# A change to a kernel

A Trainium2 kernel in Tile. Each change is traced through the code before it is run; then its result is given, and at the end why.

## The kernel

This version passes the check below.

~~~python
import math
from contextlib import ExitStack
import concourse.bass as bass
import concourse.tile as tile
from concourse import mybir
from concourse.bass import ts
from concourse.masks import make_identity
from concourse._compat import with_exitstack
F32 = mybir.dt.float32
I32 = mybir.dt.int32
AF = mybir.ActivationFunctionType
ALU = mybir.AluOpType
AX = mybir.AxisListType
@with_exitstack
def kernel_body(
    ctx: ExitStack,
    tc: tile.TileContext,
    x: bass.AP,
    wq: bass.AP,
    wk: bass.AP,
    vo: bass.AP,
    qweights: bass.AP,
    scales: bass.AP,
    biases: bass.AP,
    lora_a: bass.AP,
    lora_b: bass.AP,
    ln_gamma: bass.AP,
    ln_beta: bass.AP,
    out: bass.AP,
):
    nc = tc.nc
    B, T, D = x.shape
    H, R, _ = wq.shape
    NL = qweights.shape[0]
    NB = NL // 2
    NG = scales.shape[2]
    GROUP = D // NG
    LR = lora_a.shape[1]
    P = 128
    NC = T // P
    Q4 = P // 32
    EPS = 1e-5
    HP = H // 2
    HALF = 8.0
    PERIOD = 2 * HALF
    assert 2 * R == P and H % 2 == 0
    assert D == P and T == NC * P == 512
    const = ctx.enter_context(tc.tile_pool(name="const", bufs=1))
    work = ctx.enter_context(tc.tile_pool(name="work", bufs=3))
    small = ctx.enter_context(tc.tile_pool(name="small", bufs=8))
    psum = ctx.enter_context(tc.tile_pool(name="psum", bufs=1, space=bass.MemoryType.PSUM))
    def bank(name, tag="proj"):
        return psum.tile([P, NC, P], F32, tag=tag, name=name, bufs=1)
    ident = const.tile([P, P], F32, name="ident")
    make_identity(nc, ident)
    mhalf = const.tile([P, NC], F32, name="mhalf")
    nc.gpsimd.memset(mhalf, -0.5)
    vecs = const.tile([P, D], F32, name="vecs")
    nc.gpsimd.memset(vecs, 0.0)
    dummy = const.tile([P, 4], F32, name="dummy")
    nc.gpsimd.memset(dummy, 0.0)
    xs = [const.tile([P, NC, D], F32, name=f"x{b}") for b in range(B)]
    def load_x(b):
        nc.sync.dma_start(out=xs[b], in_=x[b].rearrange("(p c) d -> p c d", c=NC))
    q_i = const.tile([P, NL, D], I32, name="q_i")
    qk_sb = work.tile([P, 2, HP, D], F32, tag="eT", name="qk_sb", bufs=2)
    q_sb, k_sb = qk_sb[:, 0, :, :], qk_sb[:, 1, :, :]
    sc = const.tile([P, NL, NG], F32, name="sc")
    la = const.tile([LR, NL, D], F32, name="la")
    lb = const.tile([P, NL, LR], F32, name="lb")
    bias_bc = const.tile([P, NB, D], F32, name="bias_bc")
    vo_sb = const.tile([P, H, D], F32, name="vo_sb")
    groups = [(0, 2), (2, NL)]
    def load_q(l0, l1):
        nc.scalar.dma_start(
            out=q_i[:, l0:l1, :], in_=qweights.rearrange("l o d -> o l d")[:, l0:l1, :]
        )
    load_x(0)
    nc.scalar.dma_start(out=sc, in_=scales.rearrange("l o g -> o l g"))
    load_q(*groups[0])
    nc.sync.dma_start(out=lb, in_=lora_b.rearrange("l o r -> o l r"))
    nc.sync.dma_start(out=la, in_=lora_a.rearrange("l r d -> r l d"))
    load_q(*groups[1])
    nc.sync.dma_start(out=vecs[0:NL, :], in_=biases)
    nc.sync.dma_start(out=vecs[NL : NL + NB, :], in_=ln_gamma)
    nc.sync.dma_start(out=vecs[NL + NB : NL + 2 * NB, :], in_=ln_beta)
    nc.sync.dma_start(out=q_sb, in_=wq.rearrange("(g two) r d -> (two r) g d", two=2))
    nc.sync.dma_start(out=k_sb, in_=wk.rearrange("(g two) r d -> (two r) g d", two=2))
    nc.scalar.dma_start(
        out=bias_bc,
        in_=biases.rearrange("(k two) d -> two k d", two=2)[0].partition_broadcast(P),
    )
    load_x(1)
    load_x(2)
    nc.sync.dma_start(out=vo_sb, in_=vo.rearrange("h d e -> d h e"))
    for b in range(3, B):
        load_x(b)
    tasks = []
    def at(t, fn, *args):
        tasks.append((t, len(tasks), fn, args))
    def run_tasks():
        for _, _, fn, args in sorted(tasks, key=lambda x: x[:2]):
            fn(*args)
        tasks.clear()
    block = nc.cur_bb.bb.instructions
    begin = len(block)
    def table(fn):
        nc.scalar.activation(dummy[:, 0:1], dummy[:, 1:2], fn)
    warm = {}
    def busy(n):
        for _ in range(n):
            nc.tensor.transpose(warm["p"], ident, ident)
    def idle_bank(tag):
        if tag == "scores":
            p = psum.tile([P, 2, T], F32, tag=tag, name=f"warm_{tag}", bufs=2)
            warm["p"] = p[:, 0, :P]
        else:
            warm["p"] = bank(f"warm_{tag}", tag)[:, 0, :]
    cols = const.tile([P, NL + 2 * NB], F32, name="cols")
    ncol = NL + 2 * NB
    beta_at = NL + NB
    def columns():
        pt = bank("pt_cols", "f1")
        nc.tensor.transpose(pt[:, 0, :ncol], vecs[:ncol, :], ident[:ncol, :ncol])
        nc.scalar.copy(cols, pt[:, 0, :ncol])
    w = const.tile([P, NL, NG, GROUP], F32, name="w")
    wf = w.rearrange("p l g k -> p l (g k)")
    lbT = const.tile([LR, NL, P], F32, name="lbT")
    wT = const.tile([P, NL, P], F32, name="wT")
    class Weights:
        def __init__(self, l0, l1):
            self.l0, self.l1, self.n = l0, l1, l1 - l0
        def dequantized(self):
            l = slice(self.l0, self.l1)
            nc.vector.tensor_scalar(wf[:, l, :], q_i[:, l, :], 1.0 / 7.5, -1.0, ALU.mult, ALU.add)
            nc.vector.tensor_tensor(
                w[:, l], w[:, l],
                sc[:, l, :].unsqueeze(3).to_broadcast([P, self.n, NG, GROUP]), ALU.mult,
            )
        def lora_turn(self):
            self.pt = pt = bank(f"pt_lb{self.l0}", "proj")
            for l in range(self.n):
                nc.tensor.transpose(pt[:LR, l, :], lb[:, self.l0 + l, :], ident)
        def lora_keep(self):
            nc.vector.tensor_copy(lbT[:, self.l0 : self.l1, :], self.pt[:LR, : self.n, :])
        def lora(self):
            self.pl = bank(f"pl{self.l0}", "proj")
            for l in range(self.n):
                nc.tensor.matmul(
                    self.pl[:, l, :], lhsT=lbT[:, self.l0 + l, :], rhs=la[:, self.l0 + l, :],
                    start=True, stop=True,
                )
        def add(self):
            l = slice(self.l0, self.l1)
            nc.vector.tensor_tensor(wf[:, l, :], wf[:, l, :], self.pl[:, : self.n, :], ALU.add)
        def turn(self):
            pt = bank(f"pt_w{self.l0}", "proj")
            for l in range(self.n):
                nc.tensor.transpose(pt[:, l, :], wf[:, self.l0 + l, :], ident)
            nc.scalar.copy(wT[:, self.l0 : self.l1, :], pt[:, : self.n, :])
    qT_w = const.tile([P, HP, P], F32, name="qT_w")
    kT_w = const.tile([P, HP, P], F32, name="kT_w")
    def projection_weights(src, dst, g0, scale, nm, t, t_keep):
        def turn():
            pt = bank(f"pt_{nm}{g0}", "proj")
            for j in range(NC):
                nc.tensor.transpose(pt[:, j, :], src[:, g0 + j, :], ident)
            at_keep.append(pt)
        at_keep = []
        at(t, turn)
        at(t_keep, lambda: nc.scalar.mul(dst[:, g0 : g0 + NC, :], at_keep[0], scale))
    def transposed(src, name, tag):
        n = src.shape[1]
        p = bank(name, tag)
        for c in range(n):
            nc.tensor.transpose(p[:, c, :], src[:, c, :], ident)
        return p[:, :n, :]
    class Norm:
        def __init__(self, src, name, tag):
            self.src, self.name, self.tag = src, name, tag
        def stats(self):
            n = self.n = self.src.shape[1]
            st = small.tile([P, NC, 6], F32, tag="st", name=f"st_{self.name}")
            self.mv = small.tile([P, NC, 2], F32, tag="mv", name=f"mv_{self.name}")
            for c in range(n):
                nc.vector.bn_stats(out=st[:, c, :], in_=self.src[:, c, :])
            for c in range(n):
                nc.vector.bn_aggr(out=self.mv[:, c, :], in_=st[:, c, :])
        def root(self):
            n = self.n
            self.rstd = rstd = small.tile([P, NC], F32, tag="rstd", name=f"rstd_{self.name}")
            nc.gpsimd.tensor_scalar(rstd[:, :n], self.mv[:, :n, 1], EPS, None, ALU.add)
            nc.gpsimd.tensor_tensor(rstd[:, :n], rstd[:, :n], mhalf[:, :n], ALU.pow)
        def scale(self):
            z = work.tile([P, NC, D], F32, tag="z", name=f"z_{self.name}")
            for c in range(self.n):
                nc.vector.tensor_scalar(
                    z[:, c, :], self.src[:, c, :], self.mv[:, c, 0:1],
                    self.rstd[:, c : c + 1],
                    ALU.subtract, ALU.mult,
                )
            self.z = z[:, : self.n, :]
        def turn(self):
            self.p = transposed(self.z, f"p_{self.name}", self.tag)
    hTs = {}
    class Block:
        def __init__(self, f, k, b, tag):
            self.k, self.b, self.tag, self.name = k, b, tag, f"{f}_{k}_{b}"
        def first(self):
            self.py = bank(f"py{self.name}", self.tag)
            for c in range(NC):
                nc.tensor.matmul(
                    self.py[:, c, :], lhsT=hTs[self.b][:, c, :], rhs=wT[:, 2 * self.k, :],
                    start=True, stop=True,
                )
        def biased(self):
            y = work.tile([P, NC, D], F32, tag="y", name=f"y{self.name}")
            nc.vector.tensor_tensor(
                y, self.py, bias_bc[:, self.k, :].unsqueeze(1).to_broadcast([P, NC, D]), ALU.add
            )
            self.norm = Norm(y, self.name, self.tag)
            self.norm.stats()
        def root(self):
            self.norm.root()
        def scale(self):
            self.norm.scale()
        def turn(self):
            self.norm.turn()
        def gelu(self):
            k = self.k
            self.aT = work.tile([P, NC, P], F32, tag="aT", name=f"aT{self.name}")
            nc.scalar.activation(
                self.aT, self.norm.p, AF.Gelu,
                bias=cols[:, beta_at + k : beta_at + k + 1],
                scale=cols[:, NL + k : NL + k + 1],
            )
        def second(self):
            self.po = bank(f"po{self.name}", self.tag)
            nc.tensor.matmul(
                self.po, lhsT=wT[:, 2 * self.k + 1, :], rhs=self.aT, start=True, stop=True
            )
        def add(self):
            i = 2 * self.k + 1
            nc.vector.scalar_tensor_tensor(
                hTs[self.b], self.po, cols[:, i : i + 1], hTs[self.b], ALU.add, ALU.add
            )
    def ffn_start(n, f, b):
        hTs[b] = work.tile([P, NC, P], F32, tag="hT", name=f"hT{f}_{b}", bufs=4)
        nc.scalar.copy(hTs[b], n.p)
    def ffn_add(f, b, tag):
        ph = transposed(hTs[b], f"ph{f}_{b}", tag)
        nc.vector.scalar_tensor_tensor(xs[b], ph, 0.5, xs[b], ALU.mult, ALU.add)
        if f == 1:
            store(b)
    class Part:
        def __init__(self, f, b, c0, c1, tag):
            self.b, self.c = b, slice(c0, c1)
            self.n, self.tag, self.name = c1 - c0, tag, f"{f}_{b}_{c0}"
        def norm(self, src, kind):
            self.nm = Norm(src, f"{kind}{self.name}", self.tag)
            self.nm.stats()
        def root(self):
            self.nm.root()
        def scale(self):
            self.nm.scale()
        def turn(self):
            self.nm.turn()
        def start(self):
            h = work.tile([P, NC, P], F32, tag="hT", name=f"hT{self.name}", bufs=4)
            self.hT = h[:, : self.n, :]
            nc.scalar.copy(self.hT, self.nm.p)
        def bias(self, k):
            h = psum.tile([P, 2, T], F32, tag="scores", name=f"py{k}_{self.name}", bufs=2)
            self.py = h[:, 0, : self.n * D].rearrange("p (c d) -> p c d", c=self.n)
            nc.tensor.matmul(
                self.py, lhsT=ident[:, 2 * k : 2 * k + 1].to_broadcast([P, P]),
                rhs=vecs.unsqueeze(1).to_broadcast([P, self.n, D]),
                start=True, stop=False,
            )
        def first(self, k):
            for c in range(self.n):
                nc.tensor.matmul(
                    self.py[:, c, :], lhsT=self.hT[:, c, :], rhs=wT[:, 2 * k, :],
                    start=False, stop=c == self.n - 1,
                )
        def block_norm(self, k):
            self.norm(self.py, f"b{k}_")
        def gelu(self, k):
            a = work.tile([P, NC, P], F32, tag="aT", name=f"aT{k}_{self.name}")
            self.aT = a[:, : self.n, :]
            nc.scalar.activation(
                self.aT, self.nm.p, AF.Gelu,
                bias=cols[:, beta_at + k : beta_at + k + 1],
                scale=cols[:, NL + k : NL + k + 1],
            )
        def second(self, k):
            self.po = bank(f"po{k}_{self.name}", self.tag)[:, : self.n, :]
            nc.tensor.matmul(
                self.po, lhsT=wT[:, 2 * k + 1, :], rhs=self.aT, start=True, stop=True
            )
        def add(self, k):
            i = 2 * k + 1
            nc.vector.scalar_tensor_tensor(
                self.hT, self.po, cols[:, i : i + 1], self.hT, ALU.add, ALU.add
            )
        def end(self):
            self.ph = transposed(self.hT, f"ph{self.name}", self.tag)
        def sum(self):
            x = xs[self.b][:, self.c, :]
            nc.vector.scalar_tensor_tensor(x, self.ph, 0.5, x, ALU.mult, ALU.add)
    def lay_parts(f, b, times, t_block, lag, idle, then):
        HB, LAG = 5.5, 2.55
        for i in range(2):
            m = Part(f, b, 2 * i, 2 * i + 2, f"f{i}")
            for t, fn in zip(times[i], (
                lambda m=m: (m.norm(xs[b][:, m.c, :], "n"), m.root()), m.scale, m.turn, m.start,
                lambda m=m: m.bias(0),
            )):
                at(t, fn)
            for k in range(NB):
                t = t_block + HB * k + (0, lag if k == 0 else LAG)[i]
                at(t, m.first, k)
                at(t + 0.6, m.block_norm, k)
                at(t + 1.3, m.root)
                at(t + 2.5, m.scale)
                at(t + 3.0, m.turn)
                at(t + 3.6, m.gelu, k)
                at(t + 4.25, m.second, k)
                if k + 1 < NB:
                    at(t + 4.3, m.bias, k + 1)
                at(t + 5.0, m.add, k)
                if i == 0:
                    for dt, n in ((0.6, 3), (2.0, 2), (3.4, idle[k]), (4.9, 2)):
                        at(t + dt, busy, n)
            t = t_block + HB * NB + LAG * i
            at(t, m.end)
            at(t + 0.4, m.sum)
            then(m, t)
    gelu_halves = set()
    def lay_ffn(units, t0, lead={}):
        for i, unit in enumerate(units):
            if unit is None:
                continue
            f, b = unit
            tag = f"f{i}"
            n = Norm(xs[b], f"n{f}_{b}", tag)
            t = t0 + i * HALF
            for at_n, (fn, *args) in zip(
                lead.get(i) or [t + 6.0] + [t + HALF + dt for dt in (0.5, 2.6, 4.2, 6.5)],
                ((n.stats,), (n.root,), (n.scale,), (n.turn,), (ffn_start, n, f, b)),
            ):
                at(at_n, fn, *args)
            for k in range(NB):
                u = t0 + (2 + 4 * k) * HALF
                t = u + i * HALF
                m = Block(f, k, b, tag)
                gelu_halves.add(round((u + 2 * HALF) / HALF))
                at(t + 2.3, m.first)
                at(t + 6.0, m.biased)
                at(t + HALF + 0.5, m.root)
                at(u + 2 * HALF + 2.6, m.scale)
                at(u + 2 * HALF + 4.2 + i, m.turn)
                at(u + 2 * HALF + 6.5, m.gelu)
                at(u + 3 * HALF + 3.2 + i, m.second)
                at(u + 3 * HALF + 6.0, m.add)
            at(t0 + (2 + 4 * NB) * HALF + 2.3 + 1.9 * i, ffn_add, f, b, tag)
    xTs, accs = {}, {}
    def lay_attn_input(b, t):
        n = Norm(xs[b], f"an{b}", "f0")
        def keep():
            xTs[b] = work.tile([P, NC, P], F32, tag="xT", name=f"axT{b}", bufs=2)
            nc.scalar.copy(xTs[b], n.p)
        at(t + 6.0, n.stats)
        at(t + HALF + 0.5, n.root)
        at(t + HALF + 2.6, n.scale)
        at(t + HALF + 7.0, n.turn)
        at(t + HALF + 7.1, keep)
    class Pair:
        def __init__(self, b, g):
            self.b, self.g, self.name = b, g, f"{b}_{g}"
            self.last = b == B - 1 and g == HP - 1
        def project(self, wt, nm):
            self.pg = bank(f"p{nm}{self.name}")
            nc.tensor.matmul(
                self.pg, lhsT=wt[:, self.g, :], rhs=xTs[self.b], start=True, stop=True
            )
        def keep(self, nm):
            t = work.tile([P, T], F32, tag=nm, name=f"{nm}{self.name}", bufs=2)
            nc.scalar.copy(t, self.pg.rearrange("p c q -> p (c q)"))
            setattr(self, nm, t)
        def project_part(self, wt, nm, i, tag):
            self.pg = bank(f"p{nm}{self.name}_{i}", tag)[:, :2, :]
            nc.tensor.matmul(
                self.pg, lhsT=wt[:, self.g, :], rhs=xTs[self.b][:, 2 * i : 2 * i + 2, :],
                start=True, stop=True,
            )
            if i == 0:
                setattr(self, nm, work.tile(
                    [P, T], F32, tag=nm, name=f"{nm}{self.name}", bufs=2
                ))
            nc.scalar.copy(
                getattr(self, nm)[:, ts(i, T // 2)], self.pg.rearrange("p c q -> p (c q)")
            )
        def values(self, c0):
            if c0 == 0:
                self.v = work.tile(
                    [P, NC, 2, D], F32, tag="v", name=f"v{self.name}", bufs=2
                )
                self.pvs = {}
            self.pv = bank(f"pv{self.name}_{c0}", "f1" if self.last and c0 else "proj")
            self.pvs[c0] = self.pv
            for c in range(2):
                nc.tensor.matmul(
                    self.pv[:, 2 * c : 2 * c + 2, :], lhsT=xTs[self.b][:, c0 + c, :],
                    rhs=vo_sb[:, 2 * self.g : 2 * self.g + 2, :], start=True, stop=True,
                )
        def keep_values(self, c0):
            nc.scalar.copy(
                self.v[:, c0 : c0 + 2, :, :].rearrange("p c h d -> p (c h) d"), self.pvs[c0]
            )
        def scores(self, c):
            if c == 0:
                self.nm = small.tile([P, NC, 2], F32, tag="nm", name=f"nm{self.name}")
                self.den = small.tile([P, NC, 2], F32, tag="den", name=f"den{self.name}")
                self.rden = small.tile([P, NC, 2], F32, tag="rden", name=f"rden{self.name}")
                self.ps, self.e = {}, {}
            ps = psum.tile([P, 2, T], F32, tag="scores", name=f"ps{self.name}_{c}", bufs=2)
            for j in range(2):
                rows = slice(j * R, (j + 1) * R)
                nc.tensor.matmul(
                    ps[:, j, :], lhsT=self.q[rows, ts(c, P)], rhs=self.k[rows, :],
                    start=True, stop=True,
                )
            self.ps[c] = ps
        def maxima(self, c):
            nc.vector.tensor_reduce(self.nm[:, c, :], self.ps[c], AX.X, ALU.max, negate=True)
        def exps(self, c):
            e = work.tile([P, 2, T], F32, tag="e", name=f"e{self.name}_{c}", bufs=4)
            for j in range(2):
                nc.scalar.activation(
                    e[:, j, :], self.ps[c][:, j, :], AF.Exp,
                    bias=self.nm[:, c, j : j + 1], accum_out=self.den[:, c, j : j + 1],
                )
            self.e[c] = e
        def inverse(self, c):
            nc.vector.reciprocal(self.rden[:, c, :], self.den[:, c, :])
        def divide(self, c, j, engine):
            e, r = self.e[c][:, j, :], self.rden[:, c, j : j + 1]
            if engine == "pool":
                nc.gpsimd.tensor_scalar(e, e, r, None, ALU.mult)
            else:
                nc.scalar.activation(e, e, AF.Copy, scale=r)
        def turn(self, c):
            if c == 0:
                self.tr = work.tile(
                    [P, Q4, 2 * NC, NC, 32], F32, tag="tr", name=f"tr{self.name}", bufs=2
                )
            nc.vector.transpose(
                self.tr[:, :, :, c, :],
                self.e[c].rearrange("p h (k j r) -> p j (h k) r", j=Q4, r=32),
            )
        def exchange(self):
            self.eT = work.tile(
                [P, Q4, 2 * NC, P], F32, tag="eT", name=f"eT{self.name}", bufs=2
            )
            for s in range(Q4):
                for i in range(Q4):
                    j = (i + s) % Q4
                    queue = nc.scalar if self.last and i % 2 else nc.sync
                    queue.dma_start(
                        out=self.eT[32 * j : 32 * (j + 1), i, :, :].rearrange("p a q -> p (a q)"),
                        in_=self.tr[32 * i : 32 * (i + 1), j, :, :, :].rearrange(
                            "p a c r -> p (a c r)"
                        ),
                    )
        def attend(self, j, k):
            if self.g == 0 and j == 0 and k == 0:
                accs[self.b] = psum.tile([P, T], F32, tag="acc", name=f"acc{self.b}", bufs=1)
            nc.tensor.matmul(
                accs[self.b], lhsT=self.v[:, k, j, :], rhs=self.eT[:, :, j * NC + k, :],
                start=(self.g == 0 and j == 0 and k == 0),
                stop=(self.g == HP - 1 and j == 1 and k == NC - 1),
            )
    def attn_add(b):
        oT = work.tile([P, NC, P], F32, tag="oT", name=f"oT{b}", bufs=2)
        nc.vector.tensor_copy(
            oT.rearrange("p c (i q) -> p i c q", q=32),
            accs[b].rearrange("p (i c q) -> p i c q", i=Q4, q=32),
        )
        def turn():
            po = transposed(oT, f"pot{b}", "f0")
            nc.vector.tensor_tensor(xs[b], xs[b], po, ALU.add)
        return turn
    def lay_last_sum(b, t, times):
        for i in range(2):
            c = slice(2 * i, 2 * i + 2)
            oT = work.tile([P, NC, P], F32, tag="oT", name=f"oT{b}_{i}", bufs=2)[:, :2, :]
            p = []
            at(t, lambda i=i, c=c, oT=oT: (nc.scalar.copy if i else nc.vector.tensor_copy)(
                oT.rearrange("p c (i q) -> p i c q", q=32),
                accs[b].rearrange("p (i c q) -> p i c q", i=Q4, q=32)[:, :, c, :],
            ))
            at(t + times[i][0], lambda i=i, oT=oT, p=p: p.append(
                transposed(oT, f"pot{b}_{i}", f"f{i}")
            ))
            at(t + times[i][1], lambda c=c, p=p: nc.vector.tensor_tensor(
                xs[b][:, c, :], xs[b][:, c, :], p[0], ALU.add
            ))
    def lay_pair(n, b, g):
        m = Pair(b, g)
        t = n * PERIOD
        if n == 0:
            for i in range(2):
                for (wt, nm), tm, tag in zip(
                    ((kT_w, "k"), (qT_w, "q")), ((-3.6, -3.5), (-1.1, 0.3))[i],
                    (("proj", "f0"), ("proj", "f1"))[i],
                ):
                    at(tm, m.project_part, wt, nm, i, tag)
        else:
            for i, (wt, nm) in enumerate(((qT_w, "q"), (kT_w, "k"))):
                at(t - PERIOD + 2.5 + 2.7 * i, m.project, wt, nm)
                at(t - PERIOD + 3.9 + 2.3 * i, m.keep, nm)
        for c in range(NC):
            h, i = c // 2, c % 2
            u = t + h * HALF
            at(u, m.scores, c)
            at(u + 1.2 + 1.3 * i, m.maxima, c)
            at(u + 2.6 + 1.5 * i, m.exps, c)
            at(u + 4.4 + 1.2 * i, m.inverse, c)
            at(u + 4.5 + 1.2 * i, m.divide, c, 0, "pool")
            shared = "pool" if 2 * n + h in gelu_halves else "act"
            at(u + 5.0 + 0.75 * i, m.divide, c, 1, shared)
            at(u + (HALF + 2.7 if i else 6.9 if n > 1 else HALF + 2.6), m.turn, c)
        at(t + PERIOD + 2.8, m.exchange)
        for i in range(2):
            u = t + PERIOD + HALF
            at(u - HALF + 2.4 if m.last else u + 2.5 + 2.7 * i, m.values, 2 * i)
            at(u - HALF + 2.5 if m.last else u + 3.9 + 2.3 * i, m.keep_values, 2 * i)
        for i in range(2 * NC):
            u = t + 2 * PERIOD + i // NC * HALF
            at(u + (3.0, 3.5, 4.0, 5.0)[i % NC], m.attend, i // NC, i % NC)
        if g == HP - 1 and b < B - 1:
            done = []
            at(t + 3 * PERIOD - 0.1, lambda: done.append(attn_add(b)))
            at(t + 3 * PERIOD + 4.2, lambda: done[0]())
    def store(b):
        nc.sync.dma_start(out=out[b].rearrange("(p c) d -> p c d", c=NC), in_=xs[b])
    T0 = -33.0
    at(T0 + 0.1, table, AF.Gelu)
    at(T0 + 1.4, idle_bank, "acc")
    at(T0 + 1.5, busy, 18)
    at(T0 + 6.0, busy, 4)
    at(T0 + 9.65, columns)
    for (l0, l1), times in zip(groups, (
        (5.4, 5.5, 6.1, 6.55, 7.3, 7.8), (8.3, 9.0, 10.0, 11.4, 12.5, 12.65)
    )):
        m = Weights(l0, l1)
        for t, fn in zip(
            times, (m.dequantized, m.lora_turn, m.lora_keep, m.lora, m.add, m.turn)
        ):
            at(T0 + t, fn)
    for (t, t_keep), (src, dst, g0, scale, nm) in zip((
        (17.55, 18.0), (20.0, 20.4), (23.05, 23.4), (26.0, 26.1)
    ), (
        (q_sb, qT_w, 0, 1.0 / math.sqrt(D), "q"), (k_sb, kT_w, 0, 1.0, "k"),
        (q_sb, qT_w, NC, 1.0 / math.sqrt(D), "q"), (k_sb, kT_w, NC, 1.0, "k"),
    )):
        projection_weights(src, dst, g0, scale, nm, T0 + t, T0 + t_keep)
    def input_part(m, t):
        def keep():
            if m.c.start == 0:
                xTs[m.b] = work.tile([P, NC, P], F32, tag="xT", name=f"axT{m.b}", bufs=2)
            nc.scalar.copy(xTs[m.b][:, m.c, :], m.nm.p)
        at(t + 0.8, m.norm, xs[m.b][:, m.c, :], "an")
        at(t + 1.6, m.root)
        at(t + 2.9, m.scale)
        at(t + 3.6, m.turn)
        at(t + 4.1, keep)
    lay_parts(
        0, 0, [[T0 + t for t in times] for times in (
            (3.7, 6.4, 7.2, 7.6, 7.5), (4.3, 7.7, 8.2, 8.6, 9.6)
        )],
        T0 + 8.7, 2.55, (2, 2, 2), input_part,
    )
    at(T0 + 27.3, table, AF.Exp)
    for t in (26.6, 28.0, 29.9, 30.8):
        at(T0 + t, busy, 6)
    for h in range(4):
        at((h + 1) * HALF - 0.1, busy, 12)
    lay_ffn([(0, 1), (0, 2)], -2 * HALF, {
        0: (-3.3, -2.9, -1.6, 0.5, 0.6), 1: (-1.5, -1.4, 2.6, 4.2, 6.5)
    })
    for b in range(B):
        t = b * HP * PERIOD
        if b + 1 < B:
            lay_attn_input(b + 1, t + (4 if b else 12) * HALF)
        if b:
            halves = [(1, b - 1)]
            if b + 2 < B:
                halves.append((0, b + 2))
            lay_ffn(halves, t + 5 * HALF)
    for n in range(B * HP):
        lay_pair(n, n // HP, n % HP)
    E = (B * HP + 2) * PERIOD
    def store_part(m, t):
        at(t + 0.8, lambda: nc.sync.dma_start(
            out=out[m.b].rearrange("(p c) d -> p c d", c=NC)[:, m.c, :], in_=xs[m.b][:, m.c, :]
        ))
    at(E - 2 * PERIOD + 2.55, idle_bank, "scores")
    at(E - 2 * PERIOD + 2.6, busy, 12)
    lay_last_sum(B - 1, E, ((0.9, 1.4), (1.0, 2.4)))
    lay_parts(
        1, B - 1, [[E + t for t in times] for times in (
            (1.8, 3.7, 4.2, 4.6, 1.5), (2.8, 4.8, 5.3, 5.7, 1.6)
        )],
        E + 5.0, 1.4, (6, 6, 6), store_part,
    )
    at(E + 1.65, idle_bank, "acc")
    at(E + 1.7, busy, 18)
    run_tasks()
    end = len(block)
    before = {}
    for i in list(block)[begin:end]:
        if i.engine in before:
            tc.add_manual_dep(
                i, before[i.engine],
                mybir.DependencyInfo(mybir.DependencyClass.NoSync, mybir.DependencyReason.DATA),
                reason="order of the tasks",
            )
        before[i.engine] = i.name
_INS = [
    "L0_attn_x",
    "L0_attn_Q",
    "L0_attn_K",
    "L0_attn_VO",
    "L0_ffn_qweights",
    "L0_ffn_scales",
    "L0_ffn_biases",
    "L0_ffn_lora_a",
    "L0_ffn_lora_b",
    "L0_ffn_ln_gamma",
    "L0_ffn_ln_beta",
]
def kernel(**inputs):
    import numpy as _np
    import concourse.bacc as _bacc
    import concourse.tile as _tile
    from concourse import mybir as _mybir
    from concourse.bass_utils import run_bass_kernel_spmd as _run
    nc = _bacc.Bacc("TRN2", target_bir_lowering=False, num_devices=1)
    arrays, args = {}, []
    for name in _INS:
        a = _np.ascontiguousarray(inputs[name])
        arrays[f"in_{name}_dram"] = a
        args.append(
            nc.dram_tensor(
                f"in_{name}_dram", a.shape, _mybir.dt.from_np(a.dtype), kind="ExternalInput"
            ).ap()
        )
    shape = inputs["L0_attn_x"].shape
    args.append(nc.dram_tensor("out_0_dram", shape, F32, kind="ExternalOutput").ap())
    with _tile.TileContext(nc) as tc:
        kernel_body(tc, *args)
    r = _run(nc, [arrays], core_ids=[0])
    return r.results[0]["out_0_dram"]
~~~

## The check

Each version is built for the chip and then run in the instruction-level simulator with its race detector on. The run must end, and the outputs must be finite and agree with the reference within bounds. A version can fail by a data race, a semaphore race, a deadlock, NaN or inf, wrong values, a read of memory that it has not written, or a refusal by the build. The simulator fills memory that was never written with NaN and refuses most reads of bytes that still belong to an earlier tile. Tile gives a tile its slot at its first write; tiles of one tag take their slots in the order in which the code first writes them, while other ready work may be reordered; a deadlock over slots is found when the kernel is built. The race detector takes semaphore waits and drains, with what follows from them, as order. Queue order serves between TensorE's matmuls and transposes, except in the row-tile case below; on another engine it does not order a compute instruction's write after an earlier compute instruction's read, whatever the distance. It also counts as data races, when nothing orders them, two engines on one PSUM bank and 32-partition quadrant, reads included; two matmuls from different row tiles of one tiling mode into one bank and quadrant; and two Pool instructions in which different Q7 cores both read or both write the same 16 partitions, the cores being counted from each operand's start partition. A wait on an engine's compute instruction covers its earlier compute instructions. Most reads of SBUF or PSUM bytes last written under another tensor's name are refused, padding included.

## Change 1, to the kernel above

~~~diff
--- before.py
+++ after.py
@@ -41,15 +41,14 @@
     Q4 = P // 32
     EPS = 1e-5
     HP = H // 2
-    HALF = 8.0
-    PERIOD = 2 * HALF
+    SUP = 32.0
     assert 2 * R == P and H % 2 == 0
     assert D == P and T == NC * P == 512
     const = ctx.enter_context(tc.tile_pool(name="const", bufs=1))
     work = ctx.enter_context(tc.tile_pool(name="work", bufs=3))
     small = ctx.enter_context(tc.tile_pool(name="small", bufs=8))
     psum = ctx.enter_context(tc.tile_pool(name="psum", bufs=1, space=bass.MemoryType.PSUM))
-    def bank(name, tag="proj"):
+    def bank(name, tag):
         return psum.tile([P, NC, P], F32, tag=tag, name=name, bufs=1)
     ident = const.tile([P, P], F32, name="ident")
     make_identity(nc, ident)
@@ -120,7 +119,7 @@
     ncol = NL + 2 * NB
     beta_at = NL + NB
     def columns():
-        pt = bank("pt_cols", "f1")
+        pt = bank("pt_cols", "g1")
         nc.tensor.transpose(pt[:, 0, :ncol], vecs[:ncol, :], ident[:ncol, :ncol])
         nc.scalar.copy(cols, pt[:, 0, :ncol])
     w = const.tile([P, NL, NG, GROUP], F32, name="w")
@@ -138,13 +137,13 @@
                 sc[:, l, :].unsqueeze(3).to_broadcast([P, self.n, NG, GROUP]), ALU.mult,
             )
         def lora_turn(self):
-            self.pt = pt = bank(f"pt_lb{self.l0}", "proj")
+            self.pt = pt = bank(f"pt_lb{self.l0}", "acc1")
             for l in range(self.n):
                 nc.tensor.transpose(pt[:LR, l, :], lb[:, self.l0 + l, :], ident)
         def lora_keep(self):
             nc.vector.tensor_copy(lbT[:, self.l0 : self.l1, :], self.pt[:LR, : self.n, :])
         def lora(self):
-            self.pl = bank(f"pl{self.l0}", "proj")
+            self.pl = bank(f"pl{self.l0}", "acc1")
             for l in range(self.n):
                 nc.tensor.matmul(
                     self.pl[:, l, :], lhsT=lbT[:, self.l0 + l, :], rhs=la[:, self.l0 + l, :],
@@ -154,7 +153,7 @@
             l = slice(self.l0, self.l1)
             nc.vector.tensor_tensor(wf[:, l, :], wf[:, l, :], self.pl[:, : self.n, :], ALU.add)
         def turn(self):
-            pt = bank(f"pt_w{self.l0}", "proj")
+            pt = bank(f"pt_w{self.l0}", "acc1")
             for l in range(self.n):
                 nc.tensor.transpose(pt[:, l, :], wf[:, self.l0 + l, :], ident)
             nc.scalar.copy(wT[:, self.l0 : self.l1, :], pt[:, : self.n, :])
@@ -162,7 +161,7 @@
     kT_w = const.tile([P, HP, P], F32, name="kT_w")
     def projection_weights(src, dst, g0, scale, nm, t, t_keep):
         def turn():
-            pt = bank(f"pt_{nm}{g0}", "proj")
+            pt = bank(f"pt_{nm}{g0}", "acc1")
             for j in range(NC):
                 nc.tensor.transpose(pt[:, j, :], src[:, g0 + j, :], ident)
             at_keep.append(pt)
@@ -311,7 +310,7 @@
     def lay_parts(f, b, times, t_block, lag, idle, then):
         HB, LAG = 5.5, 2.55
         for i in range(2):
-            m = Part(f, b, 2 * i, 2 * i + 2, f"f{i}")
+            m = Part(f, b, 2 * i, 2 * i + 2, f"g{i}")
             for t, fn in zip(times[i], (
                 lambda m=m: (m.norm(xs[b][:, m.c, :], "n"), m.root()), m.scale, m.turn, m.start,
                 lambda m=m: m.bias(0),
@@ -336,88 +335,117 @@
             at(t, m.end)
             at(t + 0.4, m.sum)
             then(m, t)
-    gelu_halves = set()
-    def lay_ffn(units, t0, lead={}):
-        for i, unit in enumerate(units):
-            if unit is None:
-                continue
-            f, b = unit
-            tag = f"f{i}"
-            n = Norm(xs[b], f"n{f}_{b}", tag)
-            t = t0 + i * HALF
-            for at_n, (fn, *args) in zip(
-                lead.get(i) or [t + 6.0] + [t + HALF + dt for dt in (0.5, 2.6, 4.2, 6.5)],
-                ((n.stats,), (n.root,), (n.scale,), (n.turn,), (ffn_start, n, f, b)),
-            ):
+    class Unit:
+        def __init__(self, f, b):
+            self.f, self.b, self.tag = f, b, f"g{f}"
+            self.n = Norm(xs[b], f"n{f}_{b}", self.tag)
+        def lay_start(self, times, tag=None):
+            if tag:
+                self.tag = self.n.tag = tag
+            for at_n, (fn, *args) in zip(times, (
+                (self.n.stats,), (self.n.root,), (self.n.scale,), (self.n.turn,),
+                (ffn_start, self.n, self.f, self.b),
+            )):
                 at(at_n, fn, *args)
-            for k in range(NB):
-                u = t0 + (2 + 4 * k) * HALF
-                t = u + i * HALF
-                m = Block(f, k, b, tag)
-                gelu_halves.add(round((u + 2 * HALF) / HALF))
-                at(t + 2.3, m.first)
-                at(t + 6.0, m.biased)
-                at(t + HALF + 0.5, m.root)
-                at(u + 2 * HALF + 2.6, m.scale)
-                at(u + 2 * HALF + 4.2 + i, m.turn)
-                at(u + 2 * HALF + 6.5, m.gelu)
-                at(u + 3 * HALF + 3.2 + i, m.second)
-                at(u + 3 * HALF + 6.0, m.add)
-            at(t0 + (2 + 4 * NB) * HALF + 2.3 + 1.9 * i, ffn_add, f, b, tag)
-    xTs, accs = {}, {}
+        def lay_block(self, k, t, i, first=None):
+            m = Block(self.f, k, self.b, self.tag)
+            u, d, r, z, p, g = first or (
+                t + 24.5 + 0.8 * i, t + 25.4 + 1.5 * i, t + 27.0 + 1.5 * i, t + 29.5 + i,
+                t + 31.3 + 0.4 * i, t + 31.9 + 0.05 * i,
+            )
+            at(u, m.first)
+            at(d, m.biased)
+            at(r, m.root)
+            at(z, m.scale)
+            at(p, m.turn)
+            at(g, m.gelu)
+            t += 0 if first else SUP
+            at(t + 21.0 + 0.9 * i, m.second)
+            at(t + 22.0 + 0.8 * i, m.add)
+        def lay_end(self, t, i):
+            at(t + 24.5 + 0.8 * i, ffn_add, self.f, self.b, self.tag)
+    xTs, accs, part_of = {}, {}, {}
     def lay_attn_input(b, t):
-        n = Norm(xs[b], f"an{b}", "f0")
+        n = Norm(xs[b], f"an{b}", "g0")
         def keep():
             xTs[b] = work.tile([P, NC, P], F32, tag="xT", name=f"axT{b}", bufs=2)
             nc.scalar.copy(xTs[b], n.p)
-        at(t + 6.0, n.stats)
-        at(t + HALF + 0.5, n.root)
-        at(t + HALF + 2.6, n.scale)
-        at(t + HALF + 7.0, n.turn)
-        at(t + HALF + 7.1, keep)
+        at(t - SUP + 29.9, n.stats)
+        at(t - 0.5, n.root)
+        at(t + 3.6, n.scale)
+        at(t + 17.6, n.turn)
+        at(t + 18.4, keep)
+    T_SCORES = (0.2, 1.05, 5.35, 6.2, 10.5, 11.35, 15.65, 16.5)
+    T_MAX = (1.15, 2.3, 6.3, 7.45, 11.45, 12.6, 16.6, 17.75)
+    T_EXP = (2.4, 3.8, 7.6, 9.0, 12.7, 14.1, 17.9, 20.3)
+    T_INV = (3.9, 5.3, 8.65, 10.3, 14.15, 15.4, 20.1, 21.8)
+    T_POOL = (4.0, 5.4, 9.2, 10.4, 14.2, 15.5, 20.1, 21.8)
+    T_ACT = (5.3, 5.9, 10.4, 11.0, 15.5, 16.1, 21.8, 22.4)
+    T_TURN = (8.7, 10.4, 14.2, 15.5, 18.9, 20.2, 23.6, 28.4)
     class Pair:
-        def __init__(self, b, g):
-            self.b, self.g, self.name = b, g, f"{b}_{g}"
-            self.last = b == B - 1 and g == HP - 1
-        def project(self, wt, nm):
-            self.pg = bank(f"p{nm}{self.name}")
+        def __init__(self, n):
+            self.n, self.b, self.g = n, n // HP, n % HP
+            self.name = f"{self.b}_{self.g}"
+            self.last = n == B * HP - 1
+        def qk_tile(self):
+            self.qk = work.tile([P, 2, T], F32, tag="qk", name=f"qk{self.name}", bufs=2)
+        def project(self, i, tag):
+            if i == 0:
+                self.qk_tile()
+            self.pg = bank(f"p{'qk'[i]}{self.name}", tag)
             nc.tensor.matmul(
-                self.pg, lhsT=wt[:, self.g, :], rhs=xTs[self.b], start=True, stop=True
-            )
-        def keep(self, nm):
-            t = work.tile([P, T], F32, tag=nm, name=f"{nm}{self.name}", bufs=2)
-            nc.scalar.copy(t, self.pg.rearrange("p c q -> p (c q)"))
-            setattr(self, nm, t)
-        def project_part(self, wt, nm, i, tag):
-            self.pg = bank(f"p{nm}{self.name}_{i}", tag)[:, :2, :]
+                self.pg, lhsT=(qT_w, kT_w)[i][:, self.g, :], rhs=xTs[self.b],
+                start=True, stop=True,
+            )
+            pg = self.pg
+            return lambda: nc.scalar.copy(self.qk[:, i, :], pg.rearrange("p c q -> p (c q)"))
+        def lay_project(self, i, tag, t, t_keep):
+            done = []
+            at(t, lambda: done.append(self.project(i, tag)))
+            at(t_keep, lambda: done[0]())
+        def project_both(self):
+            self.qk_tile()
+            self.pg = psum.tile([P, 2, T], F32, tag="scores", name=f"pqk{self.name}", bufs=2)
+            for i in range(2):
+                nc.tensor.matmul(
+                    self.pg[:, i, :], lhsT=(qT_w, kT_w)[i][:, self.g, :], rhs=xTs[self.b],
+                    start=True, stop=True,
+                )
+        def keep_both(self):
+            nc.scalar.copy(self.qk, self.pg)
+        def project_part(self, j, i, tag):
+            pg = bank(f"p{'qk'[j]}{self.name}_{i}", tag)[:, :2, :]
             nc.tensor.matmul(
-                self.pg, lhsT=wt[:, self.g, :], rhs=xTs[self.b][:, 2 * i : 2 * i + 2, :],
+                pg, lhsT=(qT_w, kT_w)[j][:, self.g, :], rhs=xTs[self.b][:, 2 * i : 2 * i + 2, :],
                 start=True, stop=True,
             )
-            if i == 0:
-                setattr(self, nm, work.tile(
-                    [P, T], F32, tag=nm, name=f"{nm}{self.name}", bufs=2
-                ))
-            nc.scalar.copy(
-                getattr(self, nm)[:, ts(i, T // 2)], self.pg.rearrange("p c q -> p (c q)")
-            )
-        def values(self, c0):
-            if c0 == 0:
-                self.v = work.tile(
-                    [P, NC, 2, D], F32, tag="v", name=f"v{self.name}", bufs=2
-                )
-                self.pvs = {}
-            self.pv = bank(f"pv{self.name}_{c0}", "f1" if self.last and c0 else "proj")
-            self.pvs[c0] = self.pv
-            for c in range(2):
-                nc.tensor.matmul(
-                    self.pv[:, 2 * c : 2 * c + 2, :], lhsT=xTs[self.b][:, c0 + c, :],
-                    rhs=vo_sb[:, 2 * self.g : 2 * self.g + 2, :], start=True, stop=True,
-                )
-        def keep_values(self, c0):
-            nc.scalar.copy(
-                self.v[:, c0 : c0 + 2, :, :].rearrange("p c h d -> p (c h) d"), self.pvs[c0]
-            )
+            nc.scalar.copy(self.qk[:, j, ts(i, T // 2)], pg.rearrange("p c q -> p (c q)"))
+        def v_tile(self):
+            self.v = work.tile([P, NC, 2, D], F32, tag="v", name=f"v{self.name}", bufs=2)
+        def value(self, p, c):
+            nc.tensor.matmul(
+                p, lhsT=xTs[self.b][:, c, :], rhs=vo_sb[:, 2 * self.g : 2 * self.g + 2, :],
+                start=True, stop=True,
+            )
+        def values(self):
+            self.v_tile()
+            self.pv = psum.tile([P, NC, 2, D], F32, tag="scores", name=f"pv{self.name}", bufs=2)
+            for c in range(NC):
+                self.value(self.pv[:, c, :, :], c)
+        def keep_values(self):
+            nc.scalar.copy(self.v, self.pv)
+        def lay_half_values(self, i, tag, t, t_keep):
+            p = []
+            def products():
+                if i == 0:
+                    self.v_tile()
+                p.append(bank(f"pv{self.name}_{i}", tag))
+                for c in range(2):
+                    self.value(p[0][:, 2 * c : 2 * c + 2, :], 2 * i + c)
+            at(t, products)
+            at(t_keep, lambda: nc.scalar.copy(
+                self.v[:, 2 * i : 2 * i + 2, :, :].rearrange("p c h d -> p (c h) d"), p[0]
+            ))
         def scores(self, c):
             if c == 0:
                 self.nm = small.tile([P, NC, 2], F32, tag="nm", name=f"nm{self.name}")
@@ -428,7 +456,7 @@
             for j in range(2):
                 rows = slice(j * R, (j + 1) * R)
                 nc.tensor.matmul(
-                    ps[:, j, :], lhsT=self.q[rows, ts(c, P)], rhs=self.k[rows, :],
+                    ps[:, j, :], lhsT=self.qk[rows, 0, ts(c, P)], rhs=self.qk[rows, 1, :],
                     start=True, stop=True,
                 )
             self.ps[c] = ps
@@ -473,22 +501,34 @@
                             "p a c r -> p (a c r)"
                         ),
                     )
-        def attend(self, j, k):
-            if self.g == 0 and j == 0 and k == 0:
-                accs[self.b] = psum.tile([P, T], F32, tag="acc", name=f"acc{self.b}", bufs=1)
-            nc.tensor.matmul(
-                accs[self.b], lhsT=self.v[:, k, j, :], rhs=self.eT[:, :, j * NC + k, :],
-                start=(self.g == 0 and j == 0 and k == 0),
-                stop=(self.g == HP - 1 and j == 1 and k == NC - 1),
-            )
+        def attend(self, j, k, tiles):
+            first = self.g == 0 and j == 0 and k == 0
+            if first:
+                accs[self.b] = [
+                    psum.tile([P, T], F32, tag=f"acc{i}", name=f"acc{i}_{self.b}", bufs=1)
+                    for i in range(2)
+                ]
+            end = self.g == HP - 1 and k == NC - 1
+            for i in range(tiles):
+                rows = slice(i * P // tiles, (i + 1) * P // tiles)
+                nc.tensor.matmul(
+                    accs[self.b][i], lhsT=self.v[rows, k, j, :],
+                    rhs=self.eT[rows, :, j * NC + k, :], start=first,
+                    stop=end and (j == 1 or i == 1)
+                    or self.b == B - 1 and i == 1 and self.g == HP - 3 and j == 0 and k == NC - 1,
+                )
+    def by_chunks(p, n=NC):
+        return p.rearrange("p (i c q) -> p i c q", i=Q4, q=32)
     def attn_add(b):
         oT = work.tile([P, NC, P], F32, tag="oT", name=f"oT{b}", bufs=2)
-        nc.vector.tensor_copy(
-            oT.rearrange("p c (i q) -> p i c q", q=32),
-            accs[b].rearrange("p (i c q) -> p i c q", i=Q4, q=32),
+        a = work.tile([P, T], F32, tag="a", name=f"a{b}", bufs=1)
+        nc.scalar.copy(a, accs[b][1])
+        nc.vector.tensor_tensor(
+            oT.rearrange("p c (i q) -> p i c q", q=32), by_chunks(accs[b][0]), by_chunks(a),
+            ALU.add,
         )
         def turn():
-            po = transposed(oT, f"pot{b}", "f0")
+            po = transposed(oT, f"pot{b}", "g1")
             nc.vector.tensor_tensor(xs[b], xs[b], po, ALU.add)
         return turn
     def lay_last_sum(b, t, times):
@@ -497,57 +537,71 @@
             oT = work.tile([P, NC, P], F32, tag="oT", name=f"oT{b}_{i}", bufs=2)[:, :2, :]
             p = []
             at(t, lambda i=i, c=c, oT=oT: (nc.scalar.copy if i else nc.vector.tensor_copy)(
-                oT.rearrange("p c (i q) -> p i c q", q=32),
-                accs[b].rearrange("p (i c q) -> p i c q", i=Q4, q=32)[:, :, c, :],
+                oT.rearrange("p c (i q) -> p i c q", q=32), by_chunks(accs[b][0])[:, :, c, :],
             ))
             at(t + times[i][0], lambda i=i, oT=oT, p=p: p.append(
-                transposed(oT, f"pot{b}_{i}", f"f{i}")
+                transposed(oT, f"pot{b}_{i}", f"g{i}")
             ))
             at(t + times[i][1], lambda c=c, p=p: nc.vector.tensor_tensor(
                 xs[b][:, c, :], xs[b][:, c, :], p[0], ALU.add
             ))
-    def lay_pair(n, b, g):
-        m = Pair(b, g)
-        t = n * PERIOD
-        if n == 0:
-            for i in range(2):
-                for (wt, nm), tm, tag in zip(
-                    ((kT_w, "k"), (qT_w, "q")), ((-3.6, -3.5), (-1.1, 0.3))[i],
-                    (("proj", "f0"), ("proj", "f1"))[i],
-                ):
-                    at(tm, m.project_part, wt, nm, i, tag)
-        else:
-            for i, (wt, nm) in enumerate(((qT_w, "q"), (kT_w, "k"))):
-                at(t - PERIOD + 2.5 + 2.7 * i, m.project, wt, nm)
-                at(t - PERIOD + 3.9 + 2.3 * i, m.keep, nm)
-        for c in range(NC):
-            h, i = c // 2, c % 2
-            u = t + h * HALF
-            at(u, m.scores, c)
-            at(u + 1.2 + 1.3 * i, m.maxima, c)
-            at(u + 2.6 + 1.5 * i, m.exps, c)
-            at(u + 4.4 + 1.2 * i, m.inverse, c)
-            at(u + 4.5 + 1.2 * i, m.divide, c, 0, "pool")
-            shared = "pool" if 2 * n + h in gelu_halves else "act"
-            at(u + 5.0 + 0.75 * i, m.divide, c, 1, shared)
-            at(u + (HALF + 2.7 if i else 6.9 if n > 1 else HALF + 2.6), m.turn, c)
-        at(t + PERIOD + 2.8, m.exchange)
-        for i in range(2):
-            u = t + PERIOD + HALF
-            at(u - HALF + 2.4 if m.last else u + 2.5 + 2.7 * i, m.values, 2 * i)
-            at(u - HALF + 2.5 if m.last else u + 3.9 + 2.3 * i, m.keep_values, 2 * i)
-        for i in range(2 * NC):
-            u = t + 2 * PERIOD + i // NC * HALF
-            at(u + (3.0, 3.5, 4.0, 5.0)[i % NC], m.attend, i // NC, i % NC)
-        if g == HP - 1 and b < B - 1:
+    def lay_other_sum(b, t):
+        a = work.tile([P, NC, P], F32, tag="oT", name=f"other{b}", bufs=2)
+        at(t, lambda: nc.scalar.copy(
+            a.rearrange("p c (i q) -> p i c q", q=32), by_chunks(accs[b][1])
+        ))
+        def add():
+            p = transposed(a, f"pother{b}", "g0")
+            nc.vector.tensor_tensor(xs[b], xs[b], p, ALU.add)
+        at(t + 1.5, add)
+    pairs = [Pair(n) for n in range(B * HP)]
+    TURNS = B * HP // 2
+    def lay_turn(s):
+        t = s * SUP
+        two = pairs[2 * s : 2 * s + 2]
+        last = s == TURNS - 1
+        for x in range(2 * NC):
+            m, c = two[x // NC], x % NC
+            early = last and x > NC + 1
+            at(t + T_SCORES[x], m.scores, c)
+            at(t + T_MAX[x], m.maxima, c)
+            at(t + (T_EXP[x] if not early else 17.9 + 1.4 * (c - 2)), m.exps, c)
+            at(t + (T_INV[x] if not early else 20.1 + 1.2 * (c - 2)), m.inverse, c)
+            at(t + (T_POOL[x] if not early else 20.2 + 1.2 * (c - 2)), m.divide, c, 0, "pool")
+            at(t + (T_ACT[x] if not early else 20.3 + 0.7 * (c - 2)), m.divide, c, 1, "act")
+            at(t + (T_TURN[x] if not early else 21.5 + 1.3 * (c - 2)), m.turn, c)
+        at(t + 16.4, two[0].exchange)
+        at(t + (29.6 if not last else 22.9), two[1].exchange)
+        if not last:
+            late = 2.3 if s % (HP // 2) == HP // 2 - 1 else 0.0
+            a, b = pairs[2 * s + 2], pairs[2 * s + 3]
+            a.lay_project(0, "g0", t + 17.7 + late, t + 18.6 + late)
+            a.lay_project(1, "g1", t + 18.5 + late, t + 19.5 + late * 0.7)
+            at(t + 26.2, b.project_both)
+            at(t + 27.9, b.keep_both)
+        if s:
+            at(t + (22.75 if not last else 22.0), two[0].values)
+            at(t + (24.5 if not last else 23.7), two[0].keep_values)
+        at(t + (27.95 if not last else 23.8), two[1].values)
+        at(t + (29.7 if not last else 25.6), two[1].keep_values)
+        if s:
+            a, b = pairs[2 * s - 2], pairs[2 * s - 1]
+            for m, j, u in ((a, 0, 1.9), (a, 1, 7.1), (b, 0, 12.2)):
+                for k in range(NC):
+                    at(t + u + 0.43 * k, m.attend, j, k, 2)
+            early = s % (HP // 2) == 0 or last
+            for k, u in enumerate((19.4, 19.8, 20.2, 20.6) if early else (19.4, 19.8, 30.0, 30.4)):
+                at(t + u, b.attend, 1, k, 1)
+        if s and s % (HP // 2) == 0:
+            r = s // (HP // 2) - 1
             done = []
-            at(t + 3 * PERIOD - 0.1, lambda: done.append(attn_add(b)))
-            at(t + 3 * PERIOD + 4.2, lambda: done[0]())
+            at(t + 22.9, lambda: done.append(attn_add(r)))
+            at(t + 25.3, lambda: done[0]())
     def store(b):
         nc.sync.dma_start(out=out[b].rearrange("(p c) d -> p c d", c=NC), in_=xs[b])
     T0 = -33.0
     at(T0 + 0.1, table, AF.Gelu)
-    at(T0 + 1.4, idle_bank, "acc")
+    at(T0 + 1.4, idle_bank, "acc0")
     at(T0 + 1.5, busy, 18)
     at(T0 + 6.0, busy, 4)
     at(T0 + 9.65, columns)
@@ -585,29 +639,60 @@
     at(T0 + 27.3, table, AF.Exp)
     for t in (26.6, 28.0, 29.9, 30.8):
         at(T0 + t, busy, 6)
-    for h in range(4):
-        at((h + 1) * HALF - 0.1, busy, 12)
-    lay_ffn([(0, 1), (0, 2)], -2 * HALF, {
-        0: (-3.3, -2.9, -1.6, 0.5, 0.6), 1: (-1.5, -1.4, 2.6, 4.2, 6.5)
-    })
+    for t in (5.3, 10.4, 15.6, 16.4 + 15.5):
+        at(t, busy, 8)
+    pairs[0].qk_tile()
+    for i in range(2):
+        for j, tm, tag in zip((1, 0), ((-3.6, -3.5), (-1.1, 0.1))[i], ("acc1", f"g{i}")):
+            at(tm, pairs[0].project_part, j, i, tag)
+    pairs[1].lay_project(0, "g1", 2.4, 3.72)
+    pairs[1].lay_project(1, "acc1", 3.2, 3.74)
+    pairs[0].lay_half_values(0, "acc1", 9.5, 10.3)
+    pairs[0].lay_half_values(1, "acc1", 13.0, 15.4)
+    for s in range(TURNS):
+        lay_turn(s)
+    for b, times, first in (
+        (1, (-3.3, -2.9, -1.6, 1.95, 3.7), (4.5, 4.9, 6.4, 8.6, 15.0, 17.65)),
+        (2, (-1.5, -1.4, 3.5, 7.1, 8.9), (9.45, 11.1, 12.5, 15.6, 17.6, 17.66)),
+    ):
+        m = Unit(0, b)
+        m.lay_start(times, f"g{b - 1}")
+        m.lay_block(0, 0.0, b - 1, first)
+        for k in (1, 2):
+            m.lay_block(k, (k - 1) * SUP, b - 1)
+        m.lay_end(2 * SUP, b - 1)
+    Q = HP // 2
     for b in range(B):
-        t = b * HP * PERIOD
-        if b + 1 < B:
-            lay_attn_input(b + 1, t + (4 if b else 12) * HALF)
+        t = b * Q * SUP
         if b:
-            halves = [(1, b - 1)]
-            if b + 2 < B:
-                halves.append((0, b + 2))
-            lay_ffn(halves, t + 5 * HALF)
-    for n in range(B * HP):
-        lay_pair(n, n // HP, n % HP)
-    E = (B * HP + 2) * PERIOD
+            lay_attn_input(b, t - SUP)
+        if b > 2:
+            u = t - 5 * SUP
+            m = Unit(0, b)
+            m.lay_start((u - 2.0, u - 1.9, u + 3.7, u + 17.65, u + 18.9))
+            for k in range(NB):
+                m.lay_block(k, u + k * SUP, 0)
+            m.lay_end(u + 3 * SUP, 0)
+        if b < B - 1:
+            u = t + (Q + 1) * SUP
+            m = Unit(1, b)
+            m.lay_start((u - 2.1, u - 1.8, u + 4.7, u + 17.5, u + 18.8))
+            for k in range(NB):
+                m.lay_block(k, u + k * SUP, 1)
+            m.lay_end(u + 3 * SUP, 1)
+    t = TURNS * SUP
+    a, b = pairs[-2:]
+    for i in range(2 * NC):
+        at(t + 10.0 + 0.43 * i, a.attend, i // NC, i % NC, 1)
+        at(t + 26.0 + 0.43 * i, b.attend, i // NC, i % NC, 1)
+    lay_other_sum(B - 1, t + 14.0)
+    E = t + 30.0
     def store_part(m, t):
         at(t + 0.8, lambda: nc.sync.dma_start(
             out=out[m.b].rearrange("(p c) d -> p c d", c=NC)[:, m.c, :], in_=xs[m.b][:, m.c, :]
         ))
-    at(E - 2 * PERIOD + 2.55, idle_bank, "scores")
-    at(E - 2 * PERIOD + 2.6, busy, 12)
+    at(t + 25.8, idle_bank, "scores")
+    at(t + 25.9, busy, 12)
     lay_last_sum(B - 1, E, ((0.9, 1.4), (1.0, 2.4)))
     lay_parts(
         1, B - 1, [[E + t for t in times] for times in (
@@ -615,7 +700,7 @@
         )],
         E + 5.0, 1.4, (6, 6, 6), store_part,
     )
-    at(E + 1.65, idle_bank, "acc")
+    at(E + 1.65, idle_bank, "acc1")
     at(E + 1.7, busy, 18)
     run_tasks()
     end = len(block)
~~~

### Trace

1. Hunks in order.
- `HALF`/`PERIOD` become `SUP = 32.0`; `bank` loses its default tag.
- Tags renamed: `f1`→`g1`, `proj`→`acc1` for the weight preparation, `f{i}`→`g{i}` in `lay_parts`.
- `lay_ffn` becomes `Unit`, with new times and tags `g0`/`g1`.
- `lay_attn_input` gets new times and tag `g0`.
- `Pair`: q and k share a `qk` tile [P,2,T]; `project_both` and `values` use tag `scores`; half values use `acc1`.
- `attend` splits into row halves over `acc0`, `acc1`, with a new `stop`.
- `attn_add` sums both through the new tile `a`; `lay_other_sum` is new.
- `lay_turn` lays two pairs per 32 units; start and tail are relaid.

2. Shapes. The shape lines of the reference are left out. R = 64 follows from `2 * R == P`. `qT_w` is filled at g0 = 0 and 4, four heads-pairs each, so HP = 8 and Q = 4. `Weights.turn` puts NL−2 slices in four slots and the `idle` tuples have three entries, so NB = 3, NL = 6. B is not printed and is at least 3.

3. PSUM banks: `g0` 1, `g1` 1, `acc0` 1, `acc1` 1, `scores` 2×2 = 4. The sum is 8, the full count. The `pv` tile [P,4,2,128] is 4 KiB, the size of `scores`; each `value` writes 256 fp32 inside one bank.

4. SBUF. `qk` takes 2×4 KiB, replacing `q` and `k` at 2×2 KiB each; `a` adds 2 KiB. The total depends on B and cannot be formed.

5. Row tiles in `attend`. With `tiles` = 2, i = 0 uses rows 0:64 into `accs[b][0]` and i = 1 rows 64:128 into `accs[b][1]`: separate tiles, separate banks. With `tiles` = 1, the 128-row matmul writes `acc0`, where row tile 0 also wrote. That is a different tiling mode, which the check's rule leaves to queue order. Does `acc1` ever see another 64-row tile? Only rows 64:128 write it in 64-row mode.

6. Sums and flags. Pair a gets j = 0, 1 split; pair b gets j = 0 split and j = 1 whole, so `acc0 + acc1` holds every term. `start=first` is true for both i at g = 0, j = 0, k = 0. For `acc1`, `stop` fires at g = 7, j = 0, k = 3, its last write. For `acc0` it fires at j = 1. In the last batch g = 6, 7 run with `tiles` = 1, so the last `acc1` write is g = 5 = HP−3, j = 0, k = 3, which the extra clause matches. `lay_other_sum` reads it at t+14, after that write.

7. Slots of `acc0`/`acc1`. Batch r ends its attends in turn 4(r+1) at +20.6; `attn_add` reads at +22.9. Batch r+1 first writes in turn 4(r+1)+1 at +1.9, later. For batch 0 the first write is at 33.9, after the last `busy` into the `acc0` warm tile at 31.9 and the `acc1` copy at 15.4.

8. `scores` rotation in a middle turn: eight `ps`, then `pv` (22.75, read 24.5), `pqk` (26.2, 27.9), `pv` (27.95, 29.7). Each takes the slot of the tile two before. `pv` at 22.75 follows x = 6 (exp 17.9); `pqk` follows x = 7 (exp 20.3); next x = 0 follows `pqk`. x = 2 at 5.35 follows exp 2.4. Every release is earlier in program order. In turn 0, `Part.bias` tiles end by about −10. In the tail, `warm_scores` is last written at E+1.7? No: `idle_bank("acc1")` at E+1.65 rebinds it first, so its writes end at t+25.9.

9. `g0`/`g1` in turn 0. `g0`: part at −3.5 and `project_part` copy; norm 1.95→3.7; `py` 4.5→4.9; turn 15.0→gelu 17.65; project 17.7→18.6; `po` 21→22; `py` 24.5→25.4; turn 31.3→31.9. `g1`: part at 0.1; project 2.4→3.72; 7.1→8.9; 9.45→11.1; 17.6→17.66; project 18.5→19.5; 21.9→22.8; 25.3→26.9; 31.7→31.95. No overlap. Before 0, `input_part` starts at T0+8.7+16.5 = −7.8: `g0` turn −4.2, keep −3.7; i = 1 turn −1.65, keep −1.15, ahead of the reads at −3.6 and −1.1.

10. Middle turns on `g0`. `Unit(0,b)` starts in turn 4b−5 ≡ 3: turn 17.65, copy 18.9; `late` moves the project to 20.0. But `lay_attn_input(b', t − SUP)` also falls in turn ≡ 3, on `g0`: turn at +17.6, keep at +18.4. For b = 3, u = 7·SUP, and `lay_attn_input(2)` has t = 8·SUP − SUP = 7·SUP. The two meet in turn 7.

11. Following that. Program order: attention norm transposes into `g0` at 17.6; unit norm transposes into `g0` at 17.65; keep (ScalarE) at 18.4 releases the first. The unit's transposes block TensorE until keep runs. Keep needs only the 17.6 transposes and earlier ScalarE work. Between lies exp x = 6 at 17.9, needing scores 15.65 and maxima 16.6, both earlier. So keep completes and TensorE resumes: a stall, no cycle.

12. `Unit(1,b)` starts in turn 4b+5 ≡ 1 on `g1`: turn 17.5, copy 18.8, while the `g1` project is laid at 18.5. It waits for the copy at 18.8. ScalarE before it: 18.6, the `g0` q copy, needing the 17.7 matmul, which is earlier on TensorE. No cycle. `lay_end` falls in turn 4b+8 ≡ 0 at 25.3 on `g1`, the same time as `done[0]()`; each is a transpose followed at once by its read. `xs[b]` gets its attention sum in turn 4b+4 at 25.3, before stats at u−2.1 = 29.9.

13. `Unit(0,1)` and `Unit(0,2)` add at 2·SUP+24.5 and +25.3; attention stats for b = 1 run at 2·SUP+29.9. `Unit(0,3)` ends in turn 10, stats at +29.9 of turn 10. The order holds.

14. SBUF rotations. `e` (4 slots): x = 4 writes at 12.7 after turn 8.7; x = 7 at 20.3 after 15.5; next x = 3 follows 28.4. `qk`: a at 18.6 follows scores 6.2; b at 27.9 follows 16.5. `v`: written at 24.5 after attends at 7.1+1.3. The second is written at 29.7, in the slot of the previous b, whose last attends are at 30.0 and 30.4 when not `early`. The copy at 29.7 waits for them. TensorE before 30.0: `values` at 27.95, needing no later ScalarE work. `eT`: the exchange at 29.6 waits likewise on the Sync queue. Those attends read the earlier `eT`, already complete. Both close as stalls.

15. `xT` (2 slots): b+1 is written in turn ≡ 3 at 18.4, into the slot of b−1. `hT` (4) and `z` (3): `z` live are the attention one 3.6→17.6, the unit one 3.7→17.65, and block ones 30.5→31.7; three slots suffice. `qk_sb` holds an `eT` slot until −7.

16. Legality. `attn_add` has one PSUM input. In `lay_last_sum`, both engines read `acc0`, serialized within one tile.

17. Weighing. No slot cycle, bank clash or missing term follows from the code. The riskiest access is `keep_values` at 29.7, waiting on attends laid later; those attends at 30.0 and 30.4 depend on nothing after it on ScalarE. The SBUF total stays open. The forecast is a pass.

Verdict before the run: it passes the check (chance of passing: 66 in 100).

### Result

The version read memory that it had not written, or went out of bounds.

~~~text
RuntimeError: Attempt to read data for sbuf tensor rden7_7_8398 (id: 1142) accessed memory that's potentially conflicting with
  - rden6_7_7506 (line 453, id: 1028)
~~~

## Trying a fix

The message says that a read of `rden7_7` met bytes still under `rden6_7`, the tile eight pairs earlier in the eight slots of `small`. Likely B = 8, so pair 7_7 lies in the last turn, where `early` holds for c = 2 and 3. For c = 3, `inverse` is laid at 20.1 + 1.2 = 21.3 and the Pool division at 21.4, but the ScalarE division at 20.3 + 0.7 = 21.0. `run_tasks` sorts by time, so `divide` reads `rden[:, 3, 1:2]` before `reciprocal` is issued; no dependency can then order them. The step 0.7 in the new `T_ACT` line set it off. A repair must put that division after 21.3 and before the turn at 22.8. The ordinary tables keep every inverse at or before its divisions.

~~~diff
--- before.py
+++ after.py
@@ -569,5 +569,5 @@
             at(t + (T_INV[x] if not early else 20.1 + 1.2 * (c - 2)), m.inverse, c)
             at(t + (T_POOL[x] if not early else 20.2 + 1.2 * (c - 2)), m.divide, c, 0, "pool")
-            at(t + (T_ACT[x] if not early else 20.3 + 0.7 * (c - 2)), m.divide, c, 1, "act")
+            at(t + (T_ACT[x] if not early else 20.3 + 1.2 * (c - 2)), m.divide, c, 1, "act")
             at(t + (T_TURN[x] if not early else 21.5 + 1.3 * (c - 2)), m.turn, c)
         at(t + 16.4, two[0].exchange)
~~~

The division for c = 3 moves to 21.5, after the inverse at 21.3 and before the turn at 22.8; c = 2 stays at 20.3. No tile, slot or bank changes, and the next ScalarE copy of that turn is at 23.7. The risk is a second fault in the tail, which the stopped run may not have reached: `lay_other_sum`, the whole-row attends and the last parts. Their orders recount cleanly, so a pass is likely. Chance of passing: 82 in 100.

The patched version passed the check.

The pass confirms that stamping the ScalarE division of c = 3 at 21.5, after the inverse at 21.3, removes the fault; nothing was run on a chip. Each division now waits for its reciprocal, so the patch cures it. It gives up only the 0.5 by which that division stood earlier in the order. The tail that the stopped run may not have reached passed too. The two runs settle `B = 8`: the patch alters only chunk 3 of the last pair, and the refused read was of pair 7_7. Two sentences of the try are too strong. Tile does order the two instructions, but the wrong way round: the reciprocal waits for the division laid before it. A repair could also have stamped the inverse earlier, after the exponential at 19.3 and before 21.0.

## Why change 1 failed

Tile orders accesses as the code emits them, and here the sorted stamps decide that order: a read emitted before its write gets no wait on it. In the kernel before the change, `inverse` at `u + 4.4 + 1.2 * i` preceded the ScalarE divide at `u + 5.0 + 0.75 * i`. By the code a chip would be harmed too: one head's chunk would be scaled by a stale reciprocal.

The trace in hindsight. No step visited the `early` times that `lay_turn` gives to chunks 2 and 3 of the last pair; the `early` in step 14 is the other one, of the attends. Step 1 reduced the hunk to "`lay_turn` lays two pairs per 32 units", step 8 ran "a middle turn", and step 14 used only the table times for `e` and left out the `small` tiles `nm`, `den` and `rden`. The trace checked slot release and cycles, and assumed that within a chunk each producer is still laid before its consumer. That order is settled by the printed formulas and does not depend on B.

Step 8 also misdates the end of the `Part.bias` tiles: the last one is read by `scale` at T0+24.75 = −8.25, not by about −10, which is still before turn 0. Step 15 gives the block tiles of `z` as 30.5→31.7 only; those laid with `i` = 0 live from 29.5 to 31.3, and three slots still suffice. Step 17 was wrong in naming `keep_values` as the riskiest access and in forecasting a pass. The stalls of steps 11, 12 and 14 closed, as the pass of the patched version shows.

To carry over. Where instructions are emitted by sorted time stamps and a change adds special times for some indices, such as a last turn, evaluate every formula for each index the branch covers. Check that the write each read needs, small statistic tiles included, sorts before that read; here equal stamps keep the order in which the tasks were laid.
